# A change to a kernel

A Trainium2 kernel in raw Bass. Each change is traced through the code before it is run; then its result is given, and at the end why.

## The inputs

From the reference program:

~~~python
kernel_name = 'mk_conv_preact_d4_conv_nchw16_r2_52a106'
~~~

The reference program's inputs, by name, type and shape:

~~~text
x: float32 [8, 16, 64, 64]
L0_conv_W: float32 [4, 4, 48, 48, 3, 3]
L0_conv_b: float32 [4, 4, 48]
L1_conv_weight: float32 [16, 16, 3, 3]
L2_conv_base_weight: float32 [16, 16, 9, 9]
L2_conv_spline_weight: float32 [16, 16, 9, 9, 8]
L2_conv_spline_scaler: float32 [16, 16, 9, 9]
L2_conv_bias_weight: float32 [16]
L3_conv_combinator: float32 [16, 144]
L3_conv_bias: float32 [16]
~~~

## The kernel

This version passes the check below. Parts that the changes do not touch are left out, as marked.

~~~python
from contextlib import ExitStack
import numpy as np
import concourse.bass as bass
from concourse import mybir
P = 128
C = 16
WD = 64
HT = 64
PIX = 512
B = 8
K3 = 3
NG = 3
# ... lines 13 to 15 left out
ONE_COLUMNS = C * TAPS
TURN_ROWS = 66
TRIPLE = 3
HALO = 2 * C
# ... lines 20 to 25 stand in the diff
BASES = 8
NJ = 2
# ... lines 28 to 33 left out
RQ = 16
RX = 32
RW = RX + 1
TS = RQ * RW
EVEN = (RQ + 1) * RW
PATCH = EVEN + TS
HOFF = EVEN
SEG = 1 + EVEN + TS
LEAD = 1 + TS
HALF = B // 2
PIECE = 2 * SEG
SLOTS_K = 4
SLOTS_F = 3
SLOTS_S = 3
SLOTS_O = 4
STORE_LAG = 4
SLOTS_1 = 3
SSLOT = 2 * SEG + 1
TOP = 1 + EVEN
EXT = TS + 2 * RW
# ... lines 54 to 60 left out
        self.kind = f"{n_in}{self.m}"
        self.pieces = 2 if self.kind == "33" else 1
        self.chunks = {3: 4, 2: 2, 1: 1}[self.m]
        self.rows = 6 * C if self.m == 3 else P
# ... lines 65 to 68 left out
    cells = []
# ... lines 70 to 88 left out
def terms(kind, h, s):
    todo = []
    if kind == "33":
        own, rest = (-1, LEAD), (2 * LEAD - 1, 3 * LEAD)
# ... lines 93 to 97 left out
    if kind in ("33", "13"):
        first = 576 if kind == "33" else 0
# ... lines 100 to 103 left out
    if kind in ("22", "21", "31"):
        n = 2 if kind == "22" else 3
        for dy in range(n):
            for dx in range(2):
                at, tile = ROW_AT[h + dy] + dx, (n - 1 - dy) * 2 + 1 - dx
# ... lines 109 to 120 left out
COPIES = {"33": [(1, 2 * LEAD, 2 * LEAD, 2 * LEAD), (0, 2 * LEAD, 3 * LEAD, LEAD - 1),
# ... lines 122 to 127 left out
OWN_COLUMNS = {"33": 2 * LEAD, "31": PATCH}
W_AT = {5: 0, 9: 0, 6: 1056, 10: 1056, 1: 2112, 2: 2592, 13: 3072,
# ... lines 130 to 132 left out
CLEARS = [(0, 1536), (1536, 3072), (3072, 4416), (4416, 5760), (5760, W2_SIZE)]
L3_AT = W2_SIZE
def build(nc, x, l0w, l0b, l1w, l2base, l2spline, l2scale, l2bias, l3w, l3bias, consts, out):
    F32, F32R = mybir.dt.float32, mybir.dt.float32r
    ALU, ACT = mybir.AluOpType, mybir.ActivationFunctionType
# ... lines 138 to 144 stand in the diff
        for o, (_, target, g) in enumerate(cell.outs):
            source_of[target, g] = (cell.k, o)
    LAT = nc.dram_tensor("lattice", (n_rows, 2 * SEG), F32, kind="Internal").ap()
    LATS = LAT.rearrange("x (s f) -> (x s) f", s=2)
# ... lines 149 to 158 left out
    pieces_before, chunks_before, stores_before = [0], [0], [0]
# ... lines 160 to 165 left out
    halves_before, copied_before, last_user, user = [0], [0], [], {}
# ... lines 167 to 170 left out
        user.update((q, s) for q in halves)
# ... lines 172 to 186 left out
    TURN_AT = {name: n + 1 for n, name in enumerate(TURNS)}
# ... lines 188 to 201 left out
    with ctx:
        def sb(name, shape, dt=F32):
            return ctx.enter_context(nc.sbuf_tensor(name, shape, dt))
        def sem(name):
            return ctx.enter_context(nc.semaphore(name))
        X = sb("X", [P, B, PIX])
        S = sb("S", [P, SLOTS_K * PIECE + SLOTS_S * SSLOT])
        F = sb("F", [P, SLOTS_F * FSLOT], F32R)
        WA = sb("WA", [P, WA_SIZE], F32R)
        WX = sb("WX", [P, 8 * P + 1600], F32R)
        W3 = sb("W3", [P, 2, 4, P], F32R)
        KS = sb("KS", [P, 1782])
# ... lines 214 to 217 left out
        ONES = TAP_TILE[0:KC, RAW_COLUMNS:RAW_COLUMNS + 2 * ONE_COLUMNS]
        RAW_ONE = [ONES[0:C, i * ONE_COLUMNS:(i + 1) * ONE_COLUMNS] for i in range(2)]
        KAN = sb("KAN", [P, FEATS * K3, KC])
        OT = sb("OT", [4 * C, 2, RQ, WD])
        CONST = TAP_TILE[:, CONST_AT:CONST_AT + P + NG * C + CB_COLUMNS]
        G = CONST[:, 0:P]
        IDF = CONST[0:NG * C, P:P + NG * C]
        CB = CONST[:, P + NG * C:P + NG * C + CB_COLUMNS]
        BN_IN = sb("BN_IN", [NG * C, C])
        BN_REP = KS[0:NG * C, P:2 * P].rearrange("k (y c) -> k y c", c=C)
        BIAS = sb("BIAS", [P, NC])
        OB_IN = sb("OB_IN", [2, C])
        OB_REP = KS[0:2, 2 * P:3 * P].rearrange("k (y c) -> k y c", c=C)
# ... lines 231 to 237 stand in the diff
        VE = sb("VE", [P, B])
        SIDE = CB[:, BASES + 3:BASES + 5]
        OWN = CB[:, BASES + 5 + YI:BASES + 5 + 2 * YI]
        REP = CB[:, BASES + 5 + 2 * YI:BASES + 5 + 2 * YI + C]
        TWOS = sb("TWOS", [P, 1])
        NHALF = sb("NHALF", [P, B])
        RS = sb("RS", [P, B])
        NBI = sb("NBI", [P, B])
        EDGE = sb("EDGE", [P, 4, BASES])
        EDGE_HI = sb("EDGE_HI", [P, BASES], F32R)
        EDGE_ROW = sb("EDGE_ROW", [P, PAIRS - 1, 2])
        W1 = WX[:, 0:8 * P].rearrange("p (a t m) -> p a t m", a=2, m=P)
        WT = WX[0:KC, 8 * P:8 * P + 1600].rearrange("p (a f) -> p a f", a=2)
# ... lines 251 to 257 stand in the diff
        F1_OWN, F1_HALO = F1[:, :, :, RW:RW + TS], F1[:, :, :, EXT:EXT + TS]
        KAN_FLAT = KAN[:, :, :].rearrange("p q k -> p (q k)")
        NS1 = [KAN_FLAT[:, r * TS:(r + 1) * TS] for r in range(2)]
# ... lines 261 to 265 left out
        GROUP_TILES = (FR[:, 0:2], FL[:, 0:2])
# ... lines 267 to 273 left out
        def wide(a):
            return a.rearrange("p (y w) -> p y w", w=RW)
# ... lines 276 to 283 left out
        def l3_slot(b):
            return L3S[max(0, b - B + 3)]
        PB = [ctx.enter_context(nc.psum_tensor(f"PB{i}", [P, 512], F32)) for i in range(8)]
        OUT_BANK = PB[0:2]
        SPLINE_BANK = (PB[5], PB[6], PB[0])
        RING_BANK = PB[3:7]
        LAST_BANK = PB[3:5]
        BIAS_BANK = PB[0]
        STAT_BANK = (PB[7], PB[2])
# ... lines 293 to 299 stand in the diff
        raw_loaded = [sem("raw_loaded0"), sem("raw_loaded1")]
        single_loaded = sem("single_loaded")
        raw_clear = sem("raw_clear")
# ... lines 303 to 305 left out
        pool_const = sem("pool_const")
# ... lines 307 to 313 stand in the diff
        wa_clear = sem("wa_clear")
        ns_clear = sem("ns_clear")
# ... lines 316 to 321 stand in the diff
        w0_loaded, w0_spread = sem("w0_loaded"), sem("w0_spread")
        tp0_stored = sem("tp0_stored")
        w1_loaded, w2_loaded, w3_loaded = sem("w1_loaded"), sem("w2_loaded"), sem("w3_loaded")
        mv_ready = sem("mv_ready")
        group_ready = sem("group_ready")
# ... lines 327 to 332 stand in the diff
        raw_read = sem("raw_read")
# ... lines 334 to 336 left out
        turned = sem("turned")
        turned_hi = sem("turned_hi")
        turned_lo = sem("turned_lo")
        l1_ns, l1_hi, l1_lo, l1_done = sem("l1_ns"), sem("l1_hi"), sem("l1_lo"), sem("l1_done")
        l1_halo = [sem(f"l1_halo{z}") for z in range(SLOTS_1)]
        l3_ns, l3_hi, l3_lo, l3_done = sem("l3_ns"), sem("l3_hi"), sem("l3_lo"), sem("l3_done")
        l3_halo = [sem(f"l3_halo{z}") for z in range(3)]
# ... lines 344 to 357 left out
        def dma_total(dmas):
            return 16 * len(list(dmas))
# ... lines 360 to 365 left out
        def raw_slot(s):
            first = halves_before[s] % SLOTS_K * PIECE
            return flat[:, first:first + cells[s // B].halves * PIECE]
        def raw_view(s, h):
# ... lines 370 to 372 left out
            return raw[0:cell.in_rows, 0:COLUMNS[cell.kind]]
        def piece_view(s, h, part):
            cell, slot = cells[s // B], (pieces_before[s] + h) % SLOTS_F
# ... lines 376 to 405 stand in the diff
            p, o = source_of[k, g]
# ... lines 407 to 425 left out
        def input_loads(s):
            k, b = divmod(s, B)
            cell, raw = cells[k], raw_slot(s)
            for g in range(cell.n_in):
                t, n = g // 2, min(cell.n_in, 2) if g < 2 else 1
                if cell.m == 3:
                    yield from row_loads(raw[g % 2 * 4 * C:(g % 2 + 1) * 4 * C, t * PIECE:(t + 1) * PIECE], k, g, b)
                else:
                    even, odd = (raw[(r * n + g % 2) * HALO:(r * n + g % 2 + 1) * HALO, t * PATCH:(t + 1) * PATCH]
                                 for r in range(2))
                    yield from patch_loads(even, odd, k, g, b)
        def output_stores(s):
            k, b = divmod(s, B)
            cell, st = cells[k], staged(s)
            if cell.m == 3:
                first = target_row(k, b, 0, 0)
                yield LAT[first:first + 3 * HALO], st[0:3 * HALO, 1:1 + 2 * SEG]
            elif cell.m == 2:
                first = target_row(k, b, 0, 0)
                for s2 in range(2):
                    yield (LAT[first:first + 4 * C, s2 * SEG:(s2 + 1) * SEG],
# ... lines 447 to 452 stand in the diff
            for s in range(2):
                for h in range(2):
                    rows = s * 4 * C + h * HALO
                    if h == 0:
                        yield dst[:, s * SEG:s * SEG + EVEN + s], st[rows:rows + HALO, 1 - s:TOP]
                    else:
# ... lines 459 to 465 stand in the diff
                return KC, 720, 0, FEATS, 80, C, KC
# ... lines 467 to 474 left out
        def taps_view(name, part):
            rows, size, skip, n, step, first, run = taps_shape(name)
# ... lines 477 to 481 left out
        def tap_stores(name):
# ... lines 483 to 489 left out
            for part in range(2):
                for v in range(4):
                    first = 0
# ... lines 493 to 642 left out
        def _(sp):
            xc, n = x.rearrange("b c h w -> (b c) (h w)"), HT * WD // XPARTS
            for i in range(XPARTS):
                sp.dma_start(XC[:, i * n:(i + 1) * n], xc[:, i * n:(i + 1) * n]).then_inc(channel_loaded[i], 16)
# ... lines 647 to 696 stand in the diff
                    sp.wait_ge(turned, TURN_AT[f"cell{RAW_STEPS[k, b] - 2}"])
                    load_taps(RAW_STEPS[k, b])
            for j in range(B):
                l1_halos(j)
            def l3_halos(b):
                slot = l3_slot(b)
                sp.wait_ge(l3_lo, b + 1)
                for dst, src in image_halos(slot[:, 0], slot[:, 1]):
                    sp.dma_start(dst, src).then_inc(l3_halo[max(0, b - B + 3)], 16)
# ... lines 706 to 725 left out
            for b in range(B - 3, B):
                sp.wait_ge(out_staged, b + 1)
                for dst, src in list(out_dmas(b))[0:2]:
                    sp.dma_start(dst, src).then_inc(stored[b % 2], 16)
            for b in range(B - 2, B):
                sp.wait_ge(stored[b % 2], sync_stores(b))
        @block.gpsimd
        def _(pool):
# ... lines 734 to 747 stand in the diff
                xv = x.rearrange("b c (q r) w -> b r c q w", r=4)
# ... lines 749 to 753 left out
            def norm(par, images, n):
                pool.wait_ge(nv_ready, n)
                pool.tensor_tensor(RS[:, images], VE[:, par], NHALF[:, par], ALU.pow).then_inc(pool_norm, 1)
                pool.wait_ge(pool_norm, n)
                pool.tensor_tensor(NBI[:, images], GM[:, par, 0], RS[:, images], ALU.mult).then_inc(norm_ready, 1)
# ... lines 759 to 761 left out
            def clear_taps(name):
                n = TURN_AT[name]
                before = TURNS[n - 2]
                if before in ("circular", "conv"):
                    loaded, to = (w1_loaded, W1) if before == "circular" else (w3_loaded, W3)
# ... lines 767 to 780 left out
            def spread_single(name, b):
                to, loaded = (W1, w1_loaded) if name == "circular" else (W3, w3_loaded)
# ... lines 783 to 835 left out
            def clear_w2(n):
                first, last = CLEARS[n]
                pool.memset(W2[:, first:last].bitcast(F32), 0.0).then_inc(w2_clear, 1)
# ... lines 839 to 845 left out
            pool.wait_ge(turned_hi, TURN_AT["cell0"])
# ... lines 847 to 853 stand in the diff
                pool.dma_start(dst, src).then_inc(w0_spread, 16)
# ... lines 855 to 956 left out
        @block.scalar
# ... lines 958 to 970 stand in the diff
                n = TURN_AT[name]
                act.wait_ge(wt_clear, n)
                act.wait_ge(turned, n)
                act.activation(taps_view(name, 0), turned_view(name), ACT.Copy).then_inc(turned_hi, 1)
            def normalise(dst, src, b, rows=slice(0, P)):
                return act.activation(dst, src, ACT.Identity, bias=NBI[rows, b:b + 1], scale=RS[rows, b:b + 1])
            def skewed(dst, b):
                for s in range(2):
                    rows = slice(s * 4 * C, (s + 1) * 4 * C)
                    last = normalise(wide(dst)[rows, :, s:s + RX], pixels(X[rows, b]), b, rows)
# ... lines 981 to 996 stand in the diff
                if i >= SLOTS_F:
                    act.wait_ge(out_done, chunks_to(i - SLOTS_F))
                act.activation(piece_view(s, h, 0), raw_view(s, h), ACT.Copy).then_inc(hi_ready, 1)
            def evacuate(s, chunks):
# ... lines 1001 to 1003 left out
                for c in chunks:
                    n = chunks_before[s] + c
                    at = 1 + (c // 2 * HOFF + c % 2 * (SEG + 1) if cell.m == 3 else c * HOFF)
# ... lines 1007 to 1052 left out
            def feature_hi(n):
# ... lines 1054 to 1060 left out
                else:
                    act.wait_ge(l1_done, B)
                act.activation(GROUP_TILES[g][:, :, :, 0], U2[n % 2].rearrange("p (o t f) -> p o t f", o=2, t=2),
                               ACT.Relu).then_inc(feat_hi, 1)
            def l3_rows(b):
                act.wait_ge(norm_ready, EVENT_AT[2, b])
# ... lines 1067 to 1069 left out
                act.wait_ge(l3_ns, b + 1)
                if 0 < b <= B - 3:
# ... lines 1072 to 1083 stand in the diff
            for s in range(STEPS):
                k, b = divmod(s, B)
                cell = cells[k]
                if s >= SLOTS_S and (s - SLOTS_S) // B < NC - 1:
                    z = s - SLOTS_S
                    act.wait_ge(image_stored[z % B], 16 * stores_before[z // B + 1])
# ... lines 1090 to 1102 stand in the diff
                    evacuate(s, range(h * part, (h + 1) * part))
                if (k, b) in TURN_STEPS:
                    turned_hi_part(TURN_STEPS[k, b])
# ... lines 1106 to 1112 stand in the diff
                if k == NC - 1 and b == 5:
                    act.wait_ge(ns_clear, 1)
                    kan_image(0)
                if k == NC - 1 and b == 6:
                    act.wait_ge(lo_ready, TOTP)
# ... lines 1118 to 1148 left out
                    act.wait_ge(l3_clear, 2)
                l3_rows(b)
# ... lines 1151 to 1157 stand in the diff
            nc.vector.memset(WT[:, :, :].bitcast(F32), 0.0).then_inc(wt_clear, 1)
            for first in (960, 2016, 2496, 2976):
                nc.vector.memset(WA[4 * C:P, first:first + 96].bitcast(F32), 0.0)
            nc.vector.memset(W1[4 * C:P, :, 2:4].bitcast(F32), 0.0).then_inc(wa_clear, 1)
            def turned_lo_part(name):
                dve.wait_ge(turned_hi, TURN_AT[name])
# ... lines 1164 to 1170 left out
            def group_stats(cols, n, scale=-1.0):
                dve.wait_ge(group_ready, n)
                g = GM[:, cols, :].rearrange("p b a -> p (b a)")
                nc.vector.tensor_scalar(g, STAT_BANK[n % 2][:, 2 * cols.start:2 * cols.stop], scale, None, ALU.mult)\
                    .then_inc(dve_step, 1)
                dve.wait_ge(dve_step, next(steps))
                m, v = GM[:, cols, 0], GM[:, cols, 1]
                nc.vector.tensor_tensor(NV[:, cols], m, m, ALU.mult).then_inc(dve_step, 1)
                dve.wait_ge(dve_step, next(steps))
                nc.vector.scalar_tensor_tensor(VE[:, cols], NV[:, cols], -1.0, v, ALU.mult, ALU.subtract)\
                    .then_inc(nv_ready, 1)
            def image_stats(blk, b):
                par = EVENT_AT[blk, b] % B
                nc.vector.bn_stats(STATS[:, par], X[:, b]).then_inc(dve_step, 1)
                dve.wait_ge(dve_step, next(steps))
                nc.vector.bn_aggr(MV[:, par], STATS[:, par]).then_inc(dve_step, 1)
                dve.wait_ge(dve_step, next(steps))
                squares(slice(par, par + 1))
            def tail(blk, b):
                n = EVENT_AT[blk, b]
# ... lines 1191 to 1205 stand in the diff
            nc.vector.bn_aggr(MV[:, 1], STATS[:, :, :]).then_inc(dve_step, 1)
            dve.wait_ge(dve_step, next(steps))
            m, v = MV[:, 1:2, 0], MV[:, 1:2, 1]
            nc.vector.tensor_tensor(NV[:, 1:2], m, m, ALU.mult).then_inc(dve_step, 1)
# ... lines 1210 to 1228 stand in the diff
                ends = wide(raw[0:COPY_ROWS, 0:PATCH])[:, :, 0:RW:RW - 1]
                nc.vector.tensor_tensor(ends, ends, MASK[:, :].rearrange("p (q m) -> p q m", q=1)
                                        .broadcast_to([COPY_ROWS, PATCH // RW, 2]), ALU.mult).then_inc(dve_step, 1)
                dve.wait_ge(dve_step, next(steps))
                nc.vector.memset(raw[0:HALO, TS:EVEN], 0.0)
# ... lines 1234 to 1243 stand in the diff
                    .then_inc(dve_step, 1)
                dve.wait_ge(dve_step, next(steps))
                nc.vector.tensor_scalar(u, f, 2.0, 2.0, ALU.min, ALU.subtract)
                nc.vector.tensor_scalar(w, f, 1.0, 1.0, ALU.min, ALU.subtract).then_inc(dve_step, 1)
                dve.wait_ge(dve_step, next(steps))
                nc.vector.tensor_tensor(f, u, u, ALU.mult)
                nc.vector.tensor_tensor(cube, w, w, ALU.mult).then_inc(dve_step, 1)
                dve.wait_ge(dve_step, next(steps))
                nc.vector.tensor_tensor(f, f, u, ALU.mult)
                nc.vector.scalar_tensor_tensor(cube, cube, 4.0, w, ALU.mult, ALU.mult).then_inc(dve_step, 1)
# ... lines 1254 to 1266 left out
            def split_lo(i):
# ... lines 1268 to 1271 left out
                own = OWN_COLUMNS.get(cell.kind)
                lo, raw, hi = piece_view(s, h, 1), raw_view(s, h), piece_view(s, h, 0).bitcast(F32)
                if own is None:
                    last = nc.vector.tensor_tensor(lo, raw, hi, ALU.subtract)
                elif cell.kind == "33":
                    nc.vector.tensor_tensor(lo[:, 0:2], raw[:, 0:2], hi[:, 0:2], ALU.subtract)
                    last = nc.vector.tensor_tensor(lo[0:4 * C, 2:4], raw[0:4 * C, 2:4], hi[0:4 * C, 2:4],
                                                   ALU.subtract)
                else:
                    nc.vector.tensor_tensor(lo[:, 0:own], raw[:, 0:own], hi[:, 0:own], ALU.subtract)
                    last = nc.vector.tensor_tensor(lo[0:4 * C, own:], raw[0:4 * C, own:], hi[0:4 * C, own:],
# ... lines 1283 to 1304 left out
            bank = BIAS_BANK[:, 0:NG * C].rearrange("p (a r g) -> p a r g", a=4, r=4)
# ... lines 1306 to 1311 left out
            last.then_inc(dve_step, 1)
            dve.wait_ge(dve_step, next(steps))
            for r in (0, 3):
                nc.vector.scalar_tensor_tensor(bias[:, 0:3, r], bank[:, 0:3, r, RIGHT], SIDE[:, 0:1], bias[:, 0:3, r],
                                               ALU.mult, ALU.add)
            nc.vector.tensor_copy(bias[:, 3, 0:3], bank[:, 3, 0:3, DOWN])
# ... lines 1318 to 1329 stand in the diff
                    turned_lo_part(TURN_STEPS[k, b])
                if (k, b) == (8, 3):
                    edge_values()
# ... lines 1333 to 1338 stand in the diff
                        l1_update(b - 5)
# ... lines 1340 to 1346 left out
                    nc.vector.tensor_tensor(pixels(X[:, b]), pixels(X[:, b]),
                                            wide(staged(s)[:, 1:1 + TS])[:, :, 0:RX], ALU.add).then_inc(added[0], 1)
# ... lines 1349 to 1362 left out
            def last_update(b):
# ... lines 1364 to 1368 left out
                for s in range(2):
                    rows = slice(s * 4 * C, (s + 1) * 4 * C)
                    last = nc.vector.scalar_tensor_tensor(
# ... lines 1372 to 1449 left out
        def _(pe):
# ... lines 1451 to 1519 left out
            def cell_step(s):
# ... lines 1521 to 1528 left out
                for p in range(cell.pieces):
# ... lines 1530 to 1532 left out
                    for c in range(per_piece):
# ... lines 1534 to 1536 left out
                        bank = pixels(RING_BANK[n % SLOTS_O][0:cell.rows, :])
                        h, parity = (c, 0) if cell.m < 3 else divmod(c, 2)
                        todo = terms(cell.kind, h, parity)
                        for j, (part, at, rows, tile) in enumerate(todo):
                            first = W_AT[k] + tile
                            base = part * (PATCH if cell.kind == "21" else PIECE) + at
                            last = nc.tensor.matmul(bank, WA[0:rows, first:first + cell.rows],
# ... lines 1544 to 1565 stand in the diff
            nc.tensor.matmul(BIAS_BANK[:, 0:NG * C], BN_REP.rearrange("k y c -> k (y c)"), IDF[:, :],
                             start=True, stop=True)
            nc.tensor.matmul(BIAS_BANK[:, 64:66], OB_REP.rearrange("k y c -> k (y c)"), IDF[0:2, 0:2],
                             start=True, stop=True).then_inc(bias_done, 1)
            pe.wait_ge(wa_clear, 3)
            def keep_warm(bank, n):
                for i in range(n):
                    nc.tensor.matmul(bank[:, :], W3[:, 0, 0], W3[:, 0].rearrange("p t m -> p (t m)"),
                                     start=True, stop=True)
            keep_warm(PB[2], 8)
# ... lines 1576 to 1606 left out
            pe.wait_ge(w3_loaded, dma_total(single_spread(W3)))
            def own_weights(t, dx):
                return [W2[:, own_tile(part, order_at(t), 1 - dx):][:, 0:P] for part in range(2)]
            def halo_step(bank, t, close):
                todo = [([W2[:, halo_weights(part, t, 1 - dx):][:, 0:P] for part in range(2)],
                         at_shift(halo_tile(t), P, dx)) for dx in range(2)]
                return products(bank, todo, False, close)
# ... lines 1614 to 1623 stand in the diff
                    pe.wait_ge(halo_rows[KAN_SETS], (b + 1) * 64)
                    halo_step(bank, PAIRS - 1, False)
                pe.wait_ge(halo_rows[g], (b + 1) * 8 * 16)
                halo_step(bank, 2 * g, False)
                halo_step(bank, 2 * g + 1, g == 1).then_inc(tile_used, 1)
            pe.wait_ge(evac_done, TOTCH)
            for b in range(B):
                bank = SPLINE_BANK[b % 3]
# ... lines 1632 to 1675 left out
    at = P + NG * C
# ... lines 1677 to 1693 left out
    rows = np.arange(3 * HALO)
# ... lines 1695 to 1708 left out
    consts = shape_constants()
# ... lines 1710 to 1715 left out
~~~

## The check

Each version is built for the chip and then run in the instruction-level simulator with its race detector on. The run must end, and the outputs must be finite and agree with the reference within bounds. A version can fail by a data race, a semaphore race, a deadlock, NaN or inf, wrong values, a read of memory that it has not written, or a refusal by the build. The simulator fills memory that was never written with NaN and refuses most reads of bytes that still belong to an earlier tile.

## Change 1, to the kernel above

~~~diff
--- before.py
+++ after.py
@@ -20,6 +20,7 @@
 YI = 8
 YB = 8
 XPARTS = 4
+INPUT_PARTS = (2, 4, 8)
 COPY_ROWS = 64
 COPY_SIZE = 2176
 ACT_STORED = 5
@@ -138,7 +139,7 @@
     cells = lattice()
     NC = len(cells)
     STEPS = NC * B
-    first_row, source_of, n_rows = {}, {}, 0
+    first_row, source_of, n_rows = {None: 0}, {(0, 0): (None, 0)}, B * HALO
     for cell in cells:
         first_row[cell.k] = n_rows
         n_rows += B * cell.m * HALO
@@ -231,7 +232,7 @@
         OB = sb("OB", [P, 2])
         STATS = sb("STATS", [P, B, 6])
         MV = sb("MV", [P, B, 2])
-        MV_OWN = sb("MV_OWN", [P, B, 2])
+        MV_OWN = sb("MV_OWN", [P, 2, 2])
         MASK = sb("MASK", [COPY_ROWS, 2])
         GM = sb("GM", [P, B, 2])
         NV = sb("NV", [P, B])
@@ -251,7 +252,9 @@
         flat = S[:, :]
         ST = flat[:, SLOTS_K * PIECE:SLOTS_K * PIECE + SLOTS_S * SSLOT].rearrange("p (z f) -> p z f", z=SLOTS_S)
         XC = X[:, :, :].rearrange("p b f -> p (b f)")
-        CHANNEL_MEAN = KS[:, 0:P]
+        XN = flat[:, 2 * PIECE:4 * PIECE]
+        PAIR_MEAN = KS[:, 0:P]
+        CHANNEL_MEAN = KS[:, 3 * P:4 * P]
         FZ = F[:, :].rearrange("p (s f) -> p s f", s=SLOTS_F)
         FP = FZ[:, :, 0:2 * PIECE].rearrange("p s (a f) -> p s a f", a=2)
         F1 = FZ[:, :, 2 * PATCH:FSLOT].rearrange("p s (a f) -> p s a f", a=2)
@@ -293,7 +296,7 @@
         TR_BANK = PB[7]
         channel_loaded = [sem(f"channel_loaded{i}") for i in range(XPARTS)]
         x_loaded = [sem(f"x_loaded{i}") for i in range(2)]
-        copy_loaded = [sem(f"copy_loaded{q}") for q in range(SLOTS_K)]
+        copy_loaded = [sem(f"copy_loaded{b}") for b in range(2)]
         upper_ready, image_ready = sem("upper_ready"), sem("image_ready")
         x_split, x_split_act = sem("x_split"), sem("x_split_act")
         const_loaded, mask_loaded, bias_loaded = sem("const_loaded"), sem("mask_loaded"), sem("bias_loaded")
@@ -307,7 +310,7 @@
         bias_rep = sem("bias_rep")
         bias_done = sem("bias_done")
         bias_ready = sem("bias_ready")
-        st_clear = sem("st_clear")
+        st_clear, xn_clear = sem("st_clear"), sem("xn_clear")
         kr_clear = sem("kr_clear")
         wt_clear = sem("wt_clear")
         w2_clear = sem("w2_clear")
@@ -316,6 +319,7 @@
         ns3_clear = sem("ns3_clear")
         l3_clear = sem("l3_clear")
         image_stored = [sem(f"image_stored{b}") for b in range(B)]
+        input_stored = [sem(f"input_stored{i}") for i in range(2)]
         image_loaded = [sem(f"image_loaded{q}") for q in range(SLOTS_K)]
         tp_stored = sem("tp_stored")
         w_loaded = [sem("w_loaded0"), sem("w_loaded1")]
@@ -327,6 +331,7 @@
         nv_ready = sem("nv_ready")
         pool_norm = sem("pool_norm")
         norm_ready = sem("norm_ready")
+        xn_act, xn_dve, xn_pool = sem("xn_act"), sem("xn_dve"), sem("xn_pool")
         dve_step = sem("dve_step")
         hi_ready = sem("hi_ready")
         lo_ready = sem("lo_ready")
@@ -376,30 +381,33 @@
             first = part * (PATCH if cell.kind == "21" else PIECE)
             to = FZ[0:cell.in_rows, slot, first:first + COLUMNS[cell.kind]]
             return to.rearrange("p (t f) -> p t f", t=4) if cell.kind == "33" else to
-        def image_copy(b):
-            at = b % SLOTS_K * PIECE
-            return flat[COPY_ROWS:P, at:at + COPY_SIZE]
+        def xn_rows(r, s, h):
+            at = r * PIECE + s * (SEG + 1) + h * EVEN
+            return wide(XN[:, at:at + TS])[:, :, 0:RX]
+        def channel_rows(r, s, h):
+            return XC.rearrange("p (q h r w s) -> p h r s q w", h=2, r=2, w=RX, s=2)[:, h, r, s]
         def copy_loads(b):
-            rows = image_copy(b)
             for r in range(2):
                 src = x[b].rearrange("c (i r) w -> r c i w", r=2)[r]
                 for s in range(2):
-                    first = r * WD + s
-                    dst = rows[r * HALO + s:(r + 1) * HALO:2, first:first + HT // 2 * WD]
+                    first = b * PIECE + r * WD + s
+                    dst = flat[COPY_ROWS + r * HALO + s:COPY_ROWS + (r + 1) * HALO:2, first:first + HT // 2 * WD]
                     yield dst.rearrange("c (i w) -> c i w", w=WD), src
         def copy_part(b, lower):
-            rows = image_copy(b)
-            if lower:
-                return rows[:, WD:WD + RQ * 2 * WD].rearrange("p (q f) -> p q f", f=2 * WD)[:, :, 0:WD + 1:2]
+            first = b * PIECE + (WD if lower else 0)
+            rows = flat[COPY_ROWS:P, first:first + (RQ * 2 * WD if lower else COPY_SIZE)]
             return rows.rearrange("p (q f) -> p q f", f=2 * WD)[:, :, 0:WD + 1:2]
         def image_part(b, lower):
             raw = raw_slot(b)[0:COPY_ROWS]
             return wide(raw[:, EVEN:PATCH] if lower else raw[:, 0:EVEN])
         def row_halves(b, s):
             return OT[:, b % 2].rearrange("p y (w s) -> p s y w", s=2)[:, s]
+        XN_ORDER = [(r, s, h) for r in range(2) for s in range(2) for h in range(2)]
         def staged(s):
             return ST[:, s % SLOTS_S]
         def target_row(p, b, o, r):
+            if p is None:
+                return r * B * C + b * C
             m = cells[p].m
             return first_row[p] + b * m * HALO + (r * m + o if m < 3 else 2 * o + r) * C
         def source_row(k, g, b, r):
@@ -447,6 +455,10 @@
                            st[s2 * 4 * C:(s2 + 1) * 4 * C, 1 - s2:1 - s2 + SEG])
             else:
                 yield from image_store(k, b, st)
+        def input_stores(i):
+            rows = slice(INPUT_PARTS[i] * C, INPUT_PARTS[i + 1] * C)
+            for r in range(2):
+                yield LAT[r * P + rows.start:r * P + rows.stop], XN[rows, r * PIECE:(r + 1) * PIECE]
         def image_store(p, b, st):
             first = target_row(p, b, 0, 0)
             dst = LAT[first:first + HALO]
@@ -459,7 +471,7 @@
                         yield dst[:, s * SEG + EVEN + s:(s + 1) * SEG], st[rows:rows + HALO, 1:2 + TS - s]
         loads_after, loaded = [], [0] * SLOTS_K
         for s in range(STEPS):
-            loaded[halves_before[s] % SLOTS_K] += dma_total(input_loads(s)) if s >= B else 0
+            loaded[halves_before[s] % SLOTS_K] += dma_total(input_loads(s)) if s >= 2 else 0
             loads_after.append(loaded[halves_before[s] % SLOTS_K])
         def taps_shape(name):
             if name == "kan":
@@ -647,50 +659,51 @@
             def load_taps(k):
                 for dst, src in raw_loads(k):
                     sp.dma_start(dst, src).then_inc(raw_loaded[k % 2], 16)
-            def load_copy(b):
-                if b >= SLOTS_K:
-                    sp.wait_ge(image_ready, b - SLOTS_K + 1)
-                for dst, src in copy_loads(b):
-                    sp.dma_start(dst, src).then_inc(copy_loaded[b % SLOTS_K], 16)
-            sp.wait_ge(kr_clear, 1)
-            for b in range(3):
-                load_copy(b)
+            sp.wait_ge(raw_clear, 1)
+            sp.dma_start(RAW_ONE[0][:, :], l1w.rearrange("o i k d -> o (i k d)")).then_inc(single_loaded, 16)
+            sp.dma_start(RAW_ONE[1][:, :], l3w).then_inc(single_loaded, 16)
+            sp.wait_ge(turned, TURN_AT["cell0"])
             sp.wait_ge(turned_hi, TURN_AT["cell0"])
             sp.wait_ge(turned_lo, TURN_AT["cell0"])
             for dst, src in first_half(tap_stores("cell0")):
                 sp.dma_start(dst, src).then_inc(tp0_stored, 16)
-            load_copy(3)
+            sp.wait_ge(kr_clear, 1)
+            for dst, src in copy_loads(0):
+                sp.dma_start(dst, src).then_inc(copy_loaded[0], 16)
+            load_taps(2)
             sp.wait_ge(tp0_stored, dma_total(first_half(tap_stores("cell0"))))
             sp.wait_ge(tp_stored, tp_after["cell0"])
             for dst, src in first_half(cell_spread(cells[0])):
                 sp.dma_start(dst, src).then_inc(w0_loaded, 16)
-            for b in range(HALF, B):
-                load_copy(b)
-            load_taps(2)
-            sp.wait_ge(raw_clear, 1)
-            sp.dma_start(RAW_ONE[0][:, :], l1w.rearrange("o i k d -> o (i k d)")).then_inc(single_loaded, 16)
-            sp.dma_start(RAW_ONE[1][:, :], l3w).then_inc(single_loaded, 16)
+            sp.wait_ge(xn_act, 1)
+            sp.wait_ge(xn_dve, 1)
+            sp.wait_ge(xn_pool, 1)
+            for i in range(2):
+                for dst, src in input_stores(i):
+                    sp.dma_start(dst, src).then_inc(input_stored[i], 16)
             def l1_halos(j):
                 z = j % SLOTS_1
                 sp.wait_ge(l1_lo, j + 1)
                 for dst, src in circular_halos(z):
                     sp.dma_start(dst, src).then_inc(l1_halo[z], 16)
             def store_outputs(s):
-                if s < B or ACT_STORED <= s // B < NC - 1:
+                if ACT_STORED <= s // B < NC - 1:
                     sp.wait_ge(evac_done, chunks_before[s + 1])
                     for dst, src in output_stores(s):
                         sp.dma_start(dst, src).then_inc(image_stored[s % B], 16)
             for s in range(STEPS):
                 k, b = divmod(s, B)
                 q, before = halves_before[s] % SLOTS_K, last_user[s]
+                if s in INPUT_PARTS[0:2]:
+                    sp.wait_ge(input_stored[INPUT_PARTS.index(s)], 2 * 16)
+                if before is not None and COPIES[cells[before // B].kind]:
+                    sp.wait_ge(raw_read, copied_before[before + 1])
+                elif before is not None:
+                    sp.wait_ge(lo_ready, pieces_before[before + 1])
                 if k:
-                    if COPIES[cells[before // B].kind]:
-                        sp.wait_ge(raw_read, copied_before[before + 1])
-                    else:
-                        sp.wait_ge(lo_ready, pieces_before[before + 1])
                     sp.wait_ge(image_stored[b], 16 * stores_before[k])
-                    for dst, src in input_loads(s):
-                        sp.dma_start(dst, src).then_inc(image_loaded[q], 16)
+                for dst, src in input_loads(s) if s >= 2 else ():
+                    sp.dma_start(dst, src).then_inc(image_loaded[q], 16)
                 if s >= STORE_LAG:
                     store_outputs(s - STORE_LAG)
                 if (k, b) in RAW_STEPS:
@@ -734,14 +747,19 @@
             pool.memset(ONES, 0.0).then_inc(raw_clear, 1)
             pool.memset(TWOS[:, :], 2.0)
             pool.memset(NHALF[:, :], -0.5).then_inc(pool_const, 1)
+            pieces = XN.rearrange("p (r f) -> p r f", r=2)
+            for start in (-1, SEG):
+                pool.memset(pieces[:, :, start + RW:start + LEAD:RW], 0.0)
+                pool.memset(pieces[:, :, start + LEAD:start + TOP], 0.0)
+                pool.memset(pieces[:, :, start + HOFF + RW:start + SEG:RW], 0.0)
+            pool.memset(pieces[:, :, SEG - 1:SEG + 1], 0.0).then_inc(xn_clear, 1)
             pool.memset(W3[:, :, :, :].bitcast(F32), 0.0).then_inc(wa_clear, 1)
             for start in (0, SEG + 1):
                 pool.memset(ST[:, :, start:start + 1], 0.0)
                 pool.memset(ST[:, :, start + RW:start + LEAD:RW], 0.0)
                 pool.memset(ST[:, :, start + LEAD:start + TOP], 0.0)
                 pool.memset(ST[:, :, start + HOFF + RW:start + SEG:RW], 0.0)
-            last = pool.memset(ST[:, :, SEG:SEG + 1], 0.0)
-            last.then_inc(st_clear, 1)
+            pool.memset(ST[:, :, SEG:SEG + 1], 0.0).then_inc(st_clear, 1)
             pool.memset(FZ[:, :, 2 * PIECE:FSLOT].bitcast(F32), 0.0).then_inc(wa_clear, 1)
             pool.wait_ge(pool_const, 1)
             def load_x(b):
@@ -847,7 +865,12 @@
             pool.wait_ge(turned_lo, TURN_AT["cell0"])
             for dst, src in second_half(tap_stores("cell0")):
                 pool.dma_start(dst, src).then_inc(tp_stored, 16)
-            norm(slice(0, B), slice(0, B), 1)
+            norm(slice(0, 3), slice(0, 3), 1)
+            pool.wait_ge(norm_ready, 1)
+            for r, s, h in XN_ORDER[6:8]:
+                last = pool.tensor_scalar(xn_rows(r, s, h), channel_rows(r, s, h), RS[:, 2:3], NBI[:, 2:3],
+                                          ALU.mult, ALU.add)
+            last.then_inc(xn_pool, 1)
             pool.wait_ge(tp0_stored, dma_total(first_half(tap_stores("cell0"))))
             pool.wait_ge(tp_stored, tp_after["cell0"])
             for dst, src in second_half(cell_spread(cells[0])):
@@ -958,13 +981,13 @@
         def _(act):
             act.dma_start(RAW[0][:, :], l0w[0, 0].rearrange("o i k d -> o (i k d)")).then_inc(raw_loaded[0], 16)
             act.dma_start(CONST, consts[:, 0:P + NG * C + CB_COLUMNS]).then_inc(const_loaded, 16)
-            for s in range(2):
-                eye = consts[s:s + 1, P:P + 2].broadcast_to([HALO, 2])
-                act.dma_start(MASK[s:COPY_ROWS:2, :], eye).then_inc(mask_loaded, 16)
             act.dma_start(RAW[1][:, :], l0w[0, 1].rearrange("o i k d -> o (i k d)")).then_inc(raw_loaded[1], 16)
             act.dma_start(BN_IN[:, :], l0b.rearrange("a r (g c) -> (a r g) c", c=C)).then_inc(bias_loaded, 16)
             act.dma_start(OB_IN[0:1, :], l2bias.rearrange("(a c) -> a c", a=1)).then_inc(bias_loaded, 16)
             act.dma_start(OB_IN[1:2, :], l3bias.rearrange("(a c) -> a c", a=1)).then_inc(bias_loaded, 16)
+            for s in range(2):
+                eye = consts[s:s + 1, P:P + 2].broadcast_to([HALO, 2])
+                act.dma_start(MASK[s:COPY_ROWS:2, :], eye).then_inc(mask_loaded, 16)
             act.wait_ge(pool_const, 1)
             act.activation(VE[:, 0:1], TWOS[:, :], ACT.Copy)
             def turned_hi_part(name):
@@ -981,16 +1004,14 @@
                 return last
             def upper_rows(b):
                 rows = slice(COPY_ROWS, P)
-                act.wait_ge(copy_loaded[b % SLOTS_K], dma_total(copy_loads(b)) * (b // SLOTS_K + 1))
-                if b >= SLOTS_K:
-                    act.wait_ge(raw_read, copied_before[b - SLOTS_K + 1])
+                act.wait_ge(copy_loaded[b], dma_total(copy_loads(b)))
                 last = normalise(image_part(b, False), copy_part(b, False), b, rows)
-                if b % 2:
+                if b:
                     last = normalise(image_part(b, True), copy_part(b, True), b, rows)
                 last.then_inc(upper_ready, 1)
             def split_hi(s, h):
                 i = pieces_before[s] + h
-                if s < B:
+                if s < 2:
                     act.wait_ge(image_ready, s + 1)
                 elif h == 0:
                     act.wait_ge(image_loaded[halves_before[s] % SLOTS_K], loads_after[s])
@@ -1072,12 +1093,18 @@
                     act.wait_ge(l3_done, b)
                 act.activation(l3_slot(b)[:, 0, 0], NS3, ACT.Copy).then_inc(l3_hi, 1)
             turned_hi_part("cell0")
+            act.wait_ge(kr_clear, 1)
+            for dst, src in copy_loads(1):
+                act.dma_start(dst, src).then_inc(copy_loaded[1], 16)
             act.wait_ge(norm_ready, 1)
+            act.wait_ge(xn_clear, 1)
+            for r, s, h in XN_ORDER[0:3]:
+                last = normalise(xn_rows(r, s, h), channel_rows(r, s, h), 2)
+            last.then_inc(xn_act, 1)
             upper_rows(0)
             split_hi(0, 0)
             upper_rows(1)
             split_hi(1, 0)
-            upper_rows(2)
             turned_hi_part("cell1")
             act.wait_ge(st_clear, 1)
             act.wait_ge(bias_ready, 1)
@@ -1090,13 +1117,11 @@
                 elif s >= SLOTS_S:
                     act.wait_ge(added[0], (s - SLOTS_S) % B + 1)
                 part = cell.chunks // cell.pieces
-                if s + 3 < B:
-                    upper_rows(s + 3)
                 for h in range(cell.pieces):
                     ahead = pieces_before[s] + h + 2
                     if ahead < TOTP:
                         split_hi(piece_step(ahead), ahead - pieces_before[piece_step(ahead)])
-                    if h == 0 and B < s <= ACT_STORED * B:
+                    if h == 0 and 0 < s <= ACT_STORED * B:
                         act.wait_ge(evac_done, chunks_before[s])
                         for dst, src in output_stores(s - 1):
                             act.dma_start(dst, src).then_inc(image_stored[(s - 1) % B], 16)
@@ -1106,7 +1131,8 @@
                 if (k, b) in X_SPLITS:
                     image = X_SPLITS[k, b]
                     act.wait_ge(x_loaded[image % 2], 4 * 16 * (image // 2 + 1))
-                    act.wait_ge(mv_ready, 1)
+                    act.wait_ge(xn_dve, 1)
+                    act.wait_ge(xn_pool, 1)
                     act.activation(pixels(X[4 * C:P, image]), row_halves(image, 1), ACT.Copy).then_inc(x_split_act, 1)
                 if k == NC - 1 and b >= 2:
                     l1_rows(b - 2)
@@ -1151,7 +1177,7 @@
         @block.vector
         def _(dve):
             steps = iter(range(1, 10000))
-            slots = flat[:, 0:SLOTS_K * PIECE].rearrange("p (q f) -> p q f", q=SLOTS_K)
+            slots = flat[:, 0:2 * PIECE].rearrange("p (q f) -> p q f", q=2)
             nc.vector.memset(slots[COPY_ROWS:P, :, 0:WD + 1], 0.0)
             nc.vector.memset(slots[COPY_ROWS:P, :, HT // 2 * WD:PIECE], 0.0)
             nc.vector.memset(slots[0:COPY_ROWS, :, SEG + LEAD:SEG + HOFF], 0.0).then_inc(kr_clear, 1)
@@ -1191,15 +1217,20 @@
                 if n > B:
                     dve.wait_ge(norm_ready, n - B)
                 group_stats(slice(n % B, n % B + 1), n)
+            def channel_means():
+                dve.wait_ge(const_loaded, 16)
+                nc.vector.tensor_tensor(PAIR_MEAN.rearrange("p (b c) -> p b c", c=C),
+                                        G[:, :].rearrange("p (b c) -> p b c", c=C),
+                                        OWN.rearrange("p (b c) -> p b c", c=1).broadcast_to([P, B, C]), ALU.mult)
+                to = CHANNEL_MEAN.rearrange("p (r c s) -> p r c s", r=4, s=2)
+                nc.vector.tensor_copy(to, G[:, 0:C].rearrange("p (r c s) -> p r c s", r=1, s=1)
+                                      .broadcast_to([P, 4, C, 2]))
             for b in range(B):
                 if b % 2 == 0:
                     dve.wait_ge(channel_loaded[b // 2], 16)
                 if b == 6:
                     turned_lo_part("cell0")
-                    dve.wait_ge(const_loaded, 16)
-                    to = CHANNEL_MEAN.rearrange("p (r c s) -> p r c s", r=4, s=2)
-                    nc.vector.tensor_copy(to, G[:, 0:C].rearrange("p (r c s) -> p r c s", r=1, s=1)
-                                          .broadcast_to([P, 4, C, 2]))
+                    channel_means()
                 last = nc.vector.bn_stats(STATS[:, b], XC[:, b * PIX:(b + 1) * PIX])
             last.then_inc(dve_step, 1)
             dve.wait_ge(dve_step, next(steps))
@@ -1210,19 +1241,24 @@
             dve.wait_ge(dve_step, next(steps))
             nc.vector.scalar_tensor_tensor(v, v, GN_EPS, NV[:, 1:2], ALU.add, ALU.add).then_inc(dve_step, 1)
             dve.wait_ge(dve_step, next(steps))
-            nc.vector.tensor_tensor(MV_OWN[:, :, :], MV[:, 1:2, :].broadcast_to([P, B, 2]),
-                                    OWN.rearrange("p (b a) -> p b a", a=1).broadcast_to([P, B, 2]), ALU.mult)\
+            own = OWN[:, 0:2].rearrange("p (b a) -> p b a", a=1).broadcast_to([P, 2, 2])
+            nc.vector.tensor_tensor(MV_OWN[:, :, :], MV[:, 1:2, :].broadcast_to([P, 2, 2]), own, ALU.mult)\
                 .then_inc(mv_ready, 1)
-            group_stats(slice(0, B), 1, -8.0)
+            dve.wait_ge(bias_loaded, 3 * 16)
+            nc.vector.tensor_copy(BN_REP, BN_IN[:, :].rearrange("k (y c) -> k y c", y=1).broadcast_to([NG * C, YI, C]))
+            nc.vector.tensor_copy(OB_REP, OB_IN[:, :].rearrange("k (y c) -> k y c", y=1).broadcast_to([2, YI, C]))\
+                .then_inc(bias_rep, 1)
+            group_stats(slice(0, 3), 1, -8.0)
+            dve.wait_ge(norm_ready, 1)
+            for r, s, h in XN_ORDER[3:6]:
+                last = nc.vector.tensor_scalar(xn_rows(r, s, h), channel_rows(r, s, h), RS[:, 2:3], NBI[:, 2:3],
+                                               ALU.mult, ALU.add)
+            last.then_inc(xn_dve, 1)
             def image_rows(b):
-                rows = slice(COPY_ROWS, P)
-                if b % 2 == 0:
-                    dve.wait_ge(norm_ready, 1)
-                    dve.wait_ge(copy_loaded[b % SLOTS_K], dma_total(copy_loads(b)) * (b // SLOTS_K + 1))
-                    if b >= SLOTS_K:
-                        dve.wait_ge(raw_read, copied_before[b - SLOTS_K + 1])
-                    nc.vector.tensor_scalar(image_part(b, True), copy_part(b, True), RS[rows, b:b + 1],
-                                            NBI[rows, b:b + 1], ALU.mult, ALU.add).then_inc(dve_step, 1)
+                if b == 0:
+                    dve.wait_ge(copy_loaded[b], dma_total(copy_loads(b)))
+                    nc.vector.tensor_scalar(image_part(b, True), copy_part(b, True), RS[COPY_ROWS:P, b:b + 1],
+                                            NBI[COPY_ROWS:P, b:b + 1], ALU.mult, ALU.add).then_inc(dve_step, 1)
                     dve.wait_ge(dve_step, next(steps))
                 dve.wait_ge(upper_ready, b + 1)
                 raw = raw_slot(b)
@@ -1234,10 +1270,6 @@
                 nc.vector.memset(raw[HALO:COPY_ROWS, 0:RW], 0.0).then_inc(image_ready, 1)
             dve.wait_ge(mask_loaded, 2 * 16)
             image_rows(0)
-            dve.wait_ge(bias_loaded, 3 * 16)
-            nc.vector.tensor_copy(BN_REP, BN_IN[:, :].rearrange("k (y c) -> k y c", y=1).broadcast_to([NG * C, YI, C]))
-            nc.vector.tensor_copy(OB_REP, OB_IN[:, :].rearrange("k (y c) -> k y c", y=1).broadcast_to([2, YI, C]))\
-                .then_inc(bias_rep, 1)
             def edge_values():
                 u, w, f, cube = (EDGE[:, i, :] for i in range(4))
                 nc.vector.scalar_tensor_tensor(f, CB[:, 0:BASES], -1.0, CB[:, 0:BASES], ALU.mult, ALU.max)\
@@ -1318,12 +1350,9 @@
             nc.vector.tensor_copy(bias[:, 3, 3:4], bank[:, 3, 3:4, RIGHT])
             nc.vector.tensor_copy(OB[:, :], BIAS_BANK[:, 64:66]).then_inc(bias_ready, 1)
             split_lo(1)
-            image_rows(2)
             turned_lo_part("cell1")
             for s in range(STEPS):
                 k, b = divmod(s, B)
-                if s + 3 < B:
-                    image_rows(s + 3)
                 for ahead in range(pieces_before[s] + 2, min(pieces_before[s + 1] + 2, TOTP)):
                     split_lo(ahead)
                 if (k, b) in TURN_STEPS:
@@ -1333,6 +1362,8 @@
                 if (k, b) in X_SPLITS:
                     image = X_SPLITS[k, b]
                     dve.wait_ge(x_loaded[image % 2], 4 * 16 * (image // 2 + 1))
+                    dve.wait_ge(xn_act, 1)
+                    dve.wait_ge(xn_pool, 1)
                     nc.vector.tensor_copy(pixels(X[0:4 * C, image]), row_halves(image, 0)).then_inc(x_split, 1)
                 if k == NC - 1:
                     if b >= 5:
@@ -1544,22 +1575,26 @@
                                                     wide(FZ[0:rows, i % SLOTS_F, base:base + TS])[:, :, 0:RX],
                                                     start=j == 0, stop=j == len(todo) - 1)
                         last.then_inc(out_done, 1)
-            def single_step(bank, weights, own, halo):
+            def own_part(bank, weights, own):
                 todo = [((weights[:, 0, 1 - dx], weights[:, 1, 1 - dx]), at_shift(own, P, dx)) for dx in range(2)]
                 products(bank, todo, True, False)
+            def halo_part(bank, weights, halo):
                 todo = [((weights[:, 0, 3 - dx], weights[:, 1, 3 - dx]), at_shift(halo, P, dx))
                         for dx in range(2)]
                 return products(bank, todo, False, True)
             def l1_step(j):
                 z = j % SLOTS_1
                 pe.wait_ge(l1_lo, j + 1)
-                pe.wait_ge(l1_halo[z], 4 * 16 * (j // SLOTS_1 + 1))
                 if j >= 2:
                     pe.wait_ge(added[1], j - 1)
-                single_step(OUT_BANK[j % 2], W1, F1_OWN[:, z], F1_HALO[:, z]).then_inc(l1_done, 1)
+                own_part(OUT_BANK[j % 2], W1, F1_OWN[:, z])
+                pe.wait_ge(l1_halo[z], 4 * 16 * (j // SLOTS_1 + 1))
+                halo_part(OUT_BANK[j % 2], W1, F1_HALO[:, z]).then_inc(l1_done, 1)
             turn("cell0")
             pe.wait_ge(mv_ready, 1)
-            nc.tensor.matmul(STAT_BANK[1][:, 0:2 * B], CHANNEL_MEAN, MV_OWN[:, :, :].rearrange("p b a -> p (b a)"),
+            nc.tensor.matmul(STAT_BANK[1][:, 0:4], CHANNEL_MEAN, MV_OWN[:, :, :].rearrange("p b a -> p (b a)"),
+                             start=True, stop=True)
+            nc.tensor.matmul(STAT_BANK[1][:, 4:6], PAIR_MEAN, MV[:, 1, :],
                              start=True, stop=True).then_inc(group_ready, 1)
             turn("cell1")
             pe.wait_ge(bias_rep, 1)
@@ -1614,10 +1649,13 @@
             def l3_step(b):
                 z = max(0, b - B + 3)
                 pe.wait_ge(l3_lo, b + 1)
-                pe.wait_ge(l3_halo[z], 4 * 16 * (b + 1 if z == 0 else 1))
                 if b >= 2:
                     pe.wait_ge(out_staged, b - 1)
-                single_step(LAST_BANK[b % 2], W3, l3_slot(b)[:, 0], l3_slot(b)[:, 1]).then_inc(l3_done, 1)
+                own_part(LAST_BANK[b % 2], W3, l3_slot(b)[:, 0])
+                if b == B - 1:
+                    keep_warm(PB[5], 12)
+                pe.wait_ge(l3_halo[z], 4 * 16 * (b + 1 if z == 0 else 1))
+                halo_part(LAST_BANK[b % 2], W3, l3_slot(b)[:, 1]).then_inc(l3_done, 1)
             def halo_steps(b, g):
                 bank = SPLINE_BANK[b % 3]
                 if g == 1:
~~~

### Trace

1. Hunks in order.
- `INPUT_PARTS`. `source_of` gains (0,0), and `first_row` gains `None`; LAT grows by B*HALO = 256 rows.
- `MV_OWN` shrinks to [P,2,2].
- `XN` aliases S columns 2*PIECE to 4*PIECE. `PAIR_MEAN` takes KS[:,0:128] and `CHANNEL_MEAN` moves to KS[:,384:512].
- Semaphores: `copy_loaded` goes from 4 to 2; `xn_clear`, `input_stored` x2, `xn_act/dve/pool` are new.
- Helpers `xn_rows`, `channel_rows`, `input_stores`; `target_row` accepts `None`; `loads_after` counts from s>=2.
- Sync: preamble reordered, copies only for image 0, inputs 2 to 7 stored and then loaded, stores of s<8 handed to ACT.
- Pool: clears XN, normalises two of its parts.
- ACT: mask loads later, copy 1, three XN parts, stores from s=1.
- DVE: clears two slots, makes both mean matrices, three XN parts, `image_rows` changed, bias copies earlier.
- PE: two stat matmuls, own/halo split in l1 and l3, `keep_warm(PB[5], 12)` at b=7.

2. Constants. RW=33, TS=528, EVEN=HOFF=561, SEG=1090, LEAD=529, TOP=562, PIECE=2180. A LAT row holds 2*SEG=2180 floats, one XN piece. `target_row(None,b,0,r)` = r*128+b*16; its last row is 255, so cell rows starting at 256 do not collide.

3. Is every XN byte that is stored also written? Data for s=0 sit at 0..527 and 561..1088, for s=1 at 1091..1618 and 1652..2179, each row leaving its 33rd column. Pool with start=-1 clears 32,65..527, then 528..560, then 593..1088 step 33. With start=1090 it clears 1123..1618 step 33, 1619..1651, and 1684..2179 step 33. The last memset clears 1089 and 1090. All 2180 columns are covered, and data and zeros do not overlap. `image_store` uses the same layout: dst 1090 takes the zero st[0], and s=1 data start at 1091.

4. Is the pixel order right? `(q h r w s)` gives q=16, y=4q+2h+r, x=2w+s. The older copy path has y=2i+r, for r=0 with i=2q+h (`lower` starts WD later), and columns of step 2. For r=0 they agree. `XN_ORDER` has 8 entries, split 0:3, 3:6, 6:8. Both operands are [128,16,32]. Pool touches SBUF only.

5. Statistics. XC partitions are (b c). `PAIR_MEAN[p,(b c)]` = G*OWN restricts the average to a partition's own image, with the -8.0 scale that undoes the mean over 8. Output columns 4:6 become GM[:,2], and `norm(slice(0,3), slice(0,3), 1)` yields RS/NBI[:,2] in (b c) layout, the column the XN instructions use. Columns 0:4 serve images 0 and 1. Both matmuls have start=True and stop=True on disjoint columns of one bank. The Trainium skill's PSUM page says first_mm clears bits, not data, so the first result survives. MV[:,1] is finished before `mv_ready`, because v is waited through `dve_step`. The mean matrices precede that on DVE with `dve_step` waits between. KS 0:128, 128:256, 256:384 and 384:512 do not overlap. Any other early users of KS would be in lines left out.

6. Do the XN writes race with X or S? DVE does not wait on `xn_clear`, but waits `norm_ready` 1, raised by a Pool instruction after the memsets; the bytes are disjoint too. X is overwritten later by `X_SPLITS`: ACT waits `xn_dve` and `xn_pool`, and DVE waits `xn_act` and `xn_pool`. The dropped `mv_ready` on ACT is covered, as `xn_dve` follows the bn_stats reads on DVE.

7. Does the load for s=2 overwrite XN while `input_stores(1)` still reads it? Sync waits only `input_stored[0]` (partitions 32:64) before s=2 and s=3. The stores still in flight read partitions 64:128. An input of cell 0 occupies `raw_slot(b)[0:COPY_ROWS]`, partitions 0:64, in `image_part`; either load branch with n_in=1 also ends at 64 (`4 * C`, or two HALO blocks). Disjoint. Partitions 0:32 are read by no store, and their writers are waited by the three xn waits. At s=4 `input_stored[1]` is waited, before images 4 to 7 are read from LAT and before any later cell's wider load.

8. `input_stored[i]`: two DMAs each, wait 32, its full total. Image 2 needs LAT rows 32:48 and 160:176, both in part 0. Image 7 needs rows up to 255, in part 1.

9. DVE now clears only slots 0 and 1, including columns 1619:1651. Are those unwritten in slots 2 and 3? XN's start=SEG memset zeroes 1619..1651 of both pieces, aligned with the slots. The gap is finite there as well.

10. Ring. For s=4, `before` is 0; the replaced ACT/DVE waits on `raw_read, copied_before[b - SLOTS_K + 1]` match the new `copied_before[before + 1]`. s=2 and s=3 have no earlier user, if `last_user` (left out) gives None. `image_loaded` counts from s>=2, and `split_hi` uses it from s>=2. `image_ready` still serves 0 and 1; `image_rows(1)` lies in omitted code. ACT makes both parts of image 1, DVE the lower part of image 0. Slot 2 is reloaded at s=6 only after s=2 was read, so one semaphore never has two loads pending.

11. Deadlock? DVE passes `bias_loaded` (ACT DMAs issued at its start), then `group_ready`, raised by PE after cell0 and `mv_ready`. Pool stores its half of cell0 taps before `norm`; sync stores the other half without waiting on Pool's norm. ACT waits `norm_ready`, writes XN, and sync then proceeds. ACT's split for s=2 occurs at s=0, after `xn_act`. No cycle appears. `load_taps(2)` rewrites RAW[0] after `turned` for cell0, a wait now explicit.

12. Stores. Sync covers k from 5 to NC-2; ACT covers s-1 from 0 to 39. At s=3 ACT waits `image_stored[0]`, issued by ACT at s=1. At s=8 sync needs image 0's store, issued long before. Steps 0 to 39 and 40 to 119 are each stored once.

13. Later norms rewrite RS[:,2] for image 2 of block 1. They follow evacuations on ACT that come after its XN work, and DVE work after `xn_dve`.

14. PE splits. Own products open the group, the bank wait (`added[1]`, `out_staged`) comes first, and the halo wait precedes the closing products. If circular halos wrote into the own tile this would race; `circular_halos` is left out, while `F1_OWN` ends at RW+TS and `F1_HALO` starts at EXT, separate ranges.

15. `keep_warm(PB[5], 12)`: PB[5] is `SPLINE_BANK[0]`, last used for b=6. l3_step(7) waits `l3_lo` 8, which needs image 7's statistics, after `update(7)` and so after `update(6)` on DVE. LAST_BANK is PB[3:5], so the open group is untouched. W3 was loaded earlier.

16. Weighing. No printed line gives a failure. The riskiest new access is the s=2 load into XN while part 1 is being stored; partitions 0:64 against 64:128 close it. Residual doubt lies in omitted bodies: `source_row`'s callers given `None`, KS users, and halo destinations. The forecast is that the version passes.

Verdict before the run: it passes the check (chance of passing: 82 in 100).

### Result

The version failed with a data race.

~~~text
PsumBankConflict: PSUM bank conflict (core 0): PE WRITE(PB2) and the earlier DVE READ(PB2) both use PSUM bank 2, partitions 0-31, and nothing orders them: the earlier instruction is DVE instruction #27 and engine PE is only synchronized with DVE instructions through #26.
Prior Instruction I-4795 : DVE TensorScalarPtr wait:S[group_ready]>=1 out=[dt.float32@GM_set:[[16, 128], [1, 6]]] in=[dt.float32@PB2_set:[[512, 128], [1, 6]], -8] op0=AluOpType.mult reverse0=False op1=AluOpType.bypass reverse1=False apply_transpose=False is_tensor_scalar_addr=False is_scalar_tensor_tensor=False is_tensor_tensor_scan=False negate_second_output=False  update:S[dve_step]++1
Current Instruction I-6334 :  PE Matmult wait:S[wa_clear]>=3 out=[dt.float32@PB2_set:[[512, 128], [1, 512]]] in=[dt.float32r@W3_set:[[1024, 128], [1, 512]], dt.float32r@W3_set:[[1024, 128], [1, 128]]] start_tensor_calc=True stop_tensor_calc=True tile_size=(128, 128) tile_position=(0, 0) 
~~~

## Trying a fix

The PE instruction is the first matmul of `keep_warm(PB[2], 8)`: 512 columns into PB2, weights from W3, waiting `wa_clear` for 3. The earlier DVE one, #27, is the scaling by -8 in `group_stats(slice(0, 3), 1, -8.0)`, which reads six columns of `STAT_BANK[1]`, also PB2. Before the change the copies that raise `bias_rep` followed `group_stats` and `image_rows(0)`, so `pe.wait_ge(bias_rep, 1)` also covered that read. The change moved them ahead of `group_stats`. The wait now reaches only DVE #26, the `OB_REP` copy, and `wa_clear` adds nothing later on DVE. The repair can order the warm-up after the read. `nv_ready` 1 follows it through `dve_step`; waiting there keeps the early bias copies and needs no other bank. At the new `keep_warm(PB[5], 12)`, `l3_lo` likely gives that order already.

~~~diff
--- before.py
+++ after.py
@@ -1608,4 +1608,5 @@
                     nc.tensor.matmul(bank[:, :], W3[:, 0, 0], W3[:, 0].rearrange("p t m -> p (t m)"),
                                      start=True, stop=True)
+            pe.wait_ge(nv_ready, 1)
             keep_warm(PB[2], 8)
             for s in range(STEPS):
~~~

`nv_ready` reaches 1 only after DVE has waited for the PB2 read, so all eight warm-up matmuls follow it. DVE needs just `group_ready` 1 from PE, issued before `turn("cell1")`, so no cycle arises. Later increments of `nv_ready` come from DVE after the counted one, so they are no semaphore race. No memory is added. The remaining risk is a second fault hidden behind this early stop, in omitted KS, halo or ring code. Chance of passing: 82 in 100.

The patched version passed the check.

The run confirms that `pe.wait_ge(nv_ready, 1)` orders the warm-up after the PB2 read and that no second fault shows in the check; the patched version was not run on a chip. The patch cures the fault and keeps the whole change. It gives up the overlap of the warm-up with the statistics, two DVE instructions past the read included. The remark on `l3_lo` rests partly on left-out lines, as its "likely" says.

## Why change 1 failed

Of the raising engine's own instructions, a semaphore wait covers none that stands after the one that carries the counted increment.

A chip is exposed too. The Trainium skill's PSUM page says that a TensorE write overlapping a VectorE read in one bank and quadrant raises `PSUM_COLLISION` and spoils reads. An earlier write would replace the statistics.

The trace in hindsight. Step 11 went past the fault. It noted that DVE passes `bias_loaded` before `group_ready`, but tested the move only for deadlock and never asked what PE's `pe.wait_ge(bias_rep, 1)` had been protecting. Step 5 placed both statistics matmuls in one bank and checked them against each other, but not against the bank's next writer. Step 15 examined the added `keep_warm(PB[5], 12)` and left out the unchanged `keep_warm(PB[2], 8)`.

The printed code was enough to raise the fault, though the body of `turn` is left out and only the message shows that it holds no wait covering the read.

Step 15 also argued from `update` and the order behind `l3_lo`, whose bodies are mostly left out, so its closing was firmer than the lines allowed. Step 16's "No printed line gives a failure" is false.

To carry over. When a semaphore increment moves earlier in an engine's stream, list the reads and writes that it now precedes, and for each waiter check whether its later accesses, unchanged ones included, conflict with them over the same bytes or the same PSUM bank and, if so, whether another wait still orders the two.
